# Reordering of the attention pipeline's steps on the Scalar, Tensor and Vector engines, with the output rounding moved at pass changes

A Trainium2 kernel in raw Bass, reviewed for correctness before it was run.

## The reference

~~~python
import numpy as np
import jax
import jax.numpy as jnp
def _softmax(x, axis=-1):
    return jax.nn.softmax(x, axis=axis)
def _gelu(x):
    return jax.nn.gelu(x, approximate=True)
def _silu(x):
    return jax.nn.silu(x)
def _sigmoid(x):
    return jax.nn.sigmoid(x)
def _layernorm(x, axis=-1, eps=1e-05):
    m = jnp.mean(x, axis=axis, keepdims=True)
    v = jnp.var(x, axis=axis, keepdims=True)
    return (x - m) / jnp.sqrt(v + eps)
def _scatter_add(tgt, idx, src, axis=0):
    return tgt.at[idx].add(src)
def _segment_sum(src, seg, n):
    return jax.ops.segment_sum(src, seg, n)
kernel_name = 'mk_flamingo_gated_d1_seqx_r4_3f2243'
def setup_inputs(seed: int=0):
    np.random.seed(seed)
    _w = jnp.asarray
    def _rec_inputs():
        import jax
        import jax.numpy as jnp
        _rk = jax.random.key(seed)
        x = -4.161e-06 + 1 * jax.random.normal(jax.random.fold_in(_rk, 1), (8, 112, 512), jnp.float32)
        _lenS = 112 - jax.random.randint(jax.random.fold_in(_rk, 7), (8,), 0, max(1, 112 // 4) + 1, jnp.int32)
        _lenS2 = 375 - jax.random.randint(jax.random.fold_in(_rk, 8), (8,), 0, max(1, 375 // 4) + 1, jnp.int32)
        _ctx_2048P = jax.random.normal(jax.random.fold_in(_rk, 11), (8, 16, 512), jnp.float32)
        _ctx_2048c = jax.random.dirichlet(jax.random.fold_in(_rk, 511), 0.3 * jnp.ones((16,), jnp.float32), (8, 375))
        _ctx_2048t = jnp.einsum('bsk,bkd->bsd', _ctx_2048c, _ctx_2048P)
        _ctx_2048t = _ctx_2048t * jax.lax.rsqrt(jnp.mean(jnp.square(_ctx_2048t)) + 1e-12) * 0.953939
        ctx_2048 = -0.000192764 + 0.999654 * (_ctx_2048t + 0.3 * jax.random.normal(jax.random.fold_in(_rk, 611), (8, 375, 512), jnp.float32))
        _g = jax.random.normal(jax.random.fold_in(_rk, 9001), (2, 1), jnp.float32)
        _g = jnp.sign(_g) * jnp.maximum(jnp.abs(_g), 1.0) + (_g == 0) * 1.0
        g_xattn = _g[0]
        g_ffn = _g[1]
        return (x, ctx_2048, g_xattn, g_ffn)
    x, ctx_2048, g_xattn, g_ffn = _rec_inputs()
    def _L0_xattn_setup():
        import jax, jax.numpy as jnp
        import numpy as np
        FP8_MAX = 448.0
        EPS = 1e-05
        def _fp8_roundtrip(x):
            return x.astype(jnp.float8_e4m3fn).astype(jnp.float32)
        def _div_clamp_fp8(x, scale):
            y = jnp.clip(x.astype(jnp.float32) / scale, -FP8_MAX, FP8_MAX)
            y = y.astype(jnp.bfloat16).astype(jnp.float32)
            return _fp8_roundtrip(y)
        def _ln(x, w, b):
            mu = jnp.mean(x, axis=-1, keepdims=True)
            var = jnp.mean(jnp.square(x - mu), axis=-1, keepdims=True)
            return (x - mu) * jax.lax.rsqrt(var + EPS) * w + b
        def _fp8_linear_pertensor(x, wq, w_scale, in_scale):
            xq = _div_clamp_fp8(x, in_scale)
            return jnp.einsum('bsi,oi->bso', xq * in_scale, wq) * w_scale
        def _gqa(q, k, v):
            scale = 1.0 / np.sqrt(q.shape[-1])
            scores = jnp.einsum('bsghd,btgd->bghst', q, k) * scale
            p = jax.nn.softmax(scores, axis=-1)
            return jnp.einsum('bghst,btgd->bsghd', p, v)
        key = jax.random.key(seed)
        ks = jax.random.split(key, 8)
        B, S, SC, H, NH, G, D = (2, 512, 128, 512, 16, 8, 128)
        def qw(k, out_f, in_f):
            w = jax.random.normal(k, (out_f, in_f), jnp.float32) * 0.02
            sc = jnp.max(jnp.abs(w)) / FP8_MAX
            return (_fp8_roundtrip(w / sc), sc.astype(jnp.float32))
        wq, wq_s = qw(ks[0], NH * D, H)
        wqx, wqx_s = qw(ks[1], NH * D, H)
        wk, wk_s = qw(ks[2], G * D, H)
        wv, wv_s = qw(ks[3], G * D, H)
        wproj, wp_s = qw(ks[4], H, 2 * NH * D)
        return {'hidden_states': jax.random.normal(ks[5], (B, S, H), jnp.float32), 'cond': jax.random.normal(ks[6], (B, SC, H), jnp.float32), 'ln_w': jnp.ones((H,), jnp.float32), 'ln_b': jnp.zeros((H,), jnp.float32), 'wq': wq, 'wq_scale': wq_s, 'q_in_scale': jnp.full((H,), 0.05, jnp.float32), 'wqx': wqx, 'wqx_scale': wqx_s, 'qx_in_scale': jnp.full((H,), 0.05, jnp.float32), 'wk': wk, 'wk_scale': wk_s, 'k_in_scale': jnp.full((H,), 0.05, jnp.float32), 'wv': wv, 'wv_scale': wv_s, 'v_in_scale': jnp.full((H,), 0.05, jnp.float32), 'w_kv_x': jax.random.normal(ks[7], (2 * G * D, H), jnp.float32) * 0.02, 'qln_w': jnp.ones((D,), jnp.float32), 'qln_b': jnp.zeros((D,), jnp.float32), 'kln_w': jnp.ones((D,), jnp.float32), 'kln_b': jnp.zeros((D,), jnp.float32), 'qxln_w': jnp.ones((D,), jnp.float32), 'qxln_b': jnp.zeros((D,), jnp.float32), 'kxln_w': jnp.ones((D,), jnp.float32), 'kxln_b': jnp.zeros((D,), jnp.float32), 'wproj': wproj, 'proj_w_scale': wp_s, 'proj_in_scale': jnp.asarray(0.05, jnp.float32), 'proj_smooth': jnp.full((2 * NH * D,), 0.05, jnp.float32)}
    _L0_xattn_all = _L0_xattn_setup()
    _L0_xattn_in = {k: v for k, v in _L0_xattn_all.items() if k in ('ln_w', 'ln_b', 'wq', 'wq_scale', 'q_in_scale', 'wqx', 'wqx_scale', 'qx_in_scale', 'wk', 'wk_scale', 'k_in_scale', 'wv', 'wv_scale', 'v_in_scale', 'w_kv_x', 'qln_w', 'qln_b', 'kln_w', 'kln_b', 'qxln_w', 'qxln_b', 'kxln_w', 'kxln_b', 'wproj', 'proj_w_scale', 'proj_in_scale', 'proj_smooth')}
    del _L0_xattn_all
    def _L0_ffn_setup():
        import jax, jax.numpy as jnp
        import numpy as np
        B, T, D = (4, 512, 512)
        E = 8
        K = 2
        F = 2048 // (E // 2)
        key = jax.random.key(seed)
        ks = jax.random.split(key, 5)
        s_in = 1.0 / np.sqrt(D)
        s_mid = 1.0 / np.sqrt(F)
        x = jax.random.normal(ks[0], (B, T, D), dtype=jnp.float32)
        Wr = jax.random.normal(ks[1], (D, E), dtype=jnp.float32) * s_in
        Wg = jax.random.normal(ks[2], (E, D, F), dtype=jnp.float32) * s_in
        Wu = jax.random.normal(ks[3], (E, D, F), dtype=jnp.float32) * s_in
        Wd = jax.random.normal(ks[4], (E, F, D), dtype=jnp.float32) * s_mid
        return {'x': x, 'Wr': Wr, 'Wg': Wg, 'Wu': Wu, 'Wd': Wd}
    _L0_ffn_all = _L0_ffn_setup()
    _L0_ffn_in = {k: v for k, v in _L0_ffn_all.items() if k in ('Wr', 'Wg', 'Wu', 'Wd')}
    del _L0_ffn_all
    return {'x': x, 'ctx_2048': ctx_2048, 'g_xattn': g_xattn, 'g_ffn': g_ffn, 'L0_xattn_ln_w': _L0_xattn_in['ln_w'], 'L0_xattn_ln_b': _L0_xattn_in['ln_b'], 'L0_xattn_wq': _L0_xattn_in['wq'], 'L0_xattn_wq_scale': _L0_xattn_in['wq_scale'], 'L0_xattn_q_in_scale': _L0_xattn_in['q_in_scale'], 'L0_xattn_wqx': _L0_xattn_in['wqx'], 'L0_xattn_wqx_scale': _L0_xattn_in['wqx_scale'], 'L0_xattn_qx_in_scale': _L0_xattn_in['qx_in_scale'], 'L0_xattn_wk': _L0_xattn_in['wk'], 'L0_xattn_wk_scale': _L0_xattn_in['wk_scale'], 'L0_xattn_k_in_scale': _L0_xattn_in['k_in_scale'], 'L0_xattn_wv': _L0_xattn_in['wv'], 'L0_xattn_wv_scale': _L0_xattn_in['wv_scale'], 'L0_xattn_v_in_scale': _L0_xattn_in['v_in_scale'], 'L0_xattn_w_kv_x': _L0_xattn_in['w_kv_x'], 'L0_xattn_qln_w': _L0_xattn_in['qln_w'], 'L0_xattn_qln_b': _L0_xattn_in['qln_b'], 'L0_xattn_kln_w': _L0_xattn_in['kln_w'], 'L0_xattn_kln_b': _L0_xattn_in['kln_b'], 'L0_xattn_qxln_w': _L0_xattn_in['qxln_w'], 'L0_xattn_qxln_b': _L0_xattn_in['qxln_b'], 'L0_xattn_kxln_w': _L0_xattn_in['kxln_w'], 'L0_xattn_kxln_b': _L0_xattn_in['kxln_b'], 'L0_xattn_wproj': _L0_xattn_in['wproj'], 'L0_xattn_proj_w_scale': _L0_xattn_in['proj_w_scale'], 'L0_xattn_proj_in_scale': _L0_xattn_in['proj_in_scale'], 'L0_xattn_proj_smooth': _L0_xattn_in['proj_smooth'], 'L0_ffn_Wr': _L0_ffn_in['Wr'], 'L0_ffn_Wg': _L0_ffn_in['Wg'], 'L0_ffn_Wu': _L0_ffn_in['Wu'], 'L0_ffn_Wd': _L0_ffn_in['Wd']}
def reference(x, ctx_2048, g_xattn, g_ffn, L0_xattn_ln_w, L0_xattn_ln_b, L0_xattn_wq, L0_xattn_wq_scale, L0_xattn_q_in_scale, L0_xattn_wqx, L0_xattn_wqx_scale, L0_xattn_qx_in_scale, L0_xattn_wk, L0_xattn_wk_scale, L0_xattn_k_in_scale, L0_xattn_wv, L0_xattn_wv_scale, L0_xattn_v_in_scale, L0_xattn_w_kv_x, L0_xattn_qln_w, L0_xattn_qln_b, L0_xattn_kln_w, L0_xattn_kln_b, L0_xattn_qxln_w, L0_xattn_qxln_b, L0_xattn_kxln_w, L0_xattn_kxln_b, L0_xattn_wproj, L0_xattn_proj_w_scale, L0_xattn_proj_in_scale, L0_xattn_proj_smooth, L0_ffn_Wr, L0_ffn_Wg, L0_ffn_Wu, L0_ffn_Wd):
    import jax
    import jax.numpy as jnp
    def _L0_xattn_ref(hidden_states, cond, ln_w, ln_b, wq, wq_scale, q_in_scale, wqx, wqx_scale, qx_in_scale, wk, wk_scale, k_in_scale, wv, wv_scale, v_in_scale, w_kv_x, qln_w, qln_b, kln_w, kln_b, qxln_w, qxln_b, kxln_w, kxln_b, wproj, proj_w_scale, proj_in_scale, proj_smooth):
        import jax, jax.numpy as jnp
        import numpy as np
        FP8_MAX = 448.0
        EPS = 1e-05
        def _fp8_roundtrip(x):
            return x.astype(jnp.float8_e4m3fn).astype(jnp.float32)
        def _div_clamp_fp8(x, scale):
            y = jnp.clip(x.astype(jnp.float32) / scale, -FP8_MAX, FP8_MAX)
            y = y.astype(jnp.bfloat16).astype(jnp.float32)
            return _fp8_roundtrip(y)
        def _ln(x, w, b):
            mu = jnp.mean(x, axis=-1, keepdims=True)
            var = jnp.mean(jnp.square(x - mu), axis=-1, keepdims=True)
            return (x - mu) * jax.lax.rsqrt(var + EPS) * w + b
        def _fp8_linear_pertensor(x, wq, w_scale, in_scale):
            xq = _div_clamp_fp8(x, in_scale)
            return jnp.einsum('bsi,oi->bso', xq * in_scale, wq) * w_scale
        def _gqa(q, k, v):
            scale = 1.0 / np.sqrt(q.shape[-1])
            scores = jnp.einsum('bsghd,btgd->bghst', q, k) * scale
            p = jax.nn.softmax(scores, axis=-1)
            return jnp.einsum('bghst,btgd->bsghd', p, v)
        b, s, _ = hidden_states.shape
        sc = cond.shape[1]
        d = qln_w.shape[0]
        nh = wq.shape[0] // d
        g = wk.shape[0] // d
        hpg = nh // g
        ln_out = _ln(hidden_states, ln_w, ln_b)
        q = _fp8_linear_pertensor(ln_out, wq, wq_scale, q_in_scale).reshape(b, s, g, hpg, d)
        q = _ln(q, qln_w, qln_b)
        k = _fp8_linear_pertensor(ln_out, wk, wk_scale, k_in_scale).reshape(b, s, g, d)
        k = _ln(k, kln_w, kln_b)
        v = _fp8_linear_pertensor(ln_out, wv, wv_scale, v_in_scale).reshape(b, s, g, d)
        core = _gqa(q, k, v).reshape(b, s, nh * d)
        qx = _fp8_linear_pertensor(ln_out, wqx, wqx_scale, qx_in_scale).reshape(b, s, g, hpg, d)
        qx = _ln(qx, qxln_w, qxln_b)
        kvx = jnp.einsum('bsi,oi->bso', cond, w_kv_x)
        kx, vx = jnp.split(kvx, 2, axis=-1)
        kx = _ln(kx.reshape(b, sc, g, d), kxln_w, kxln_b)
        vx = vx.reshape(b, sc, g, d)
        xout = _gqa(qx, kx, vx).reshape(b, s, nh * d)
        cat = jnp.concatenate([core, xout], axis=-1)
        catq = _div_clamp_fp8(cat, proj_smooth)
        return jnp.einsum('bsi,oi->bso', catq, wproj) * (proj_in_scale * proj_w_scale)
    def _L0_ffn_ref(x, Wr, Wg, Wu, Wd):
        import jax, jax.numpy as jnp
        import numpy as np
        B, T, D = (4, 512, 512)
        E = 8
        K = 2
        F = 2048 // (E // 2)
        probs = jax.nn.softmax(x @ Wr, axis=-1)
        topk_w, topk_idx = jax.lax.top_k(probs, K)
        topk_w = topk_w / jnp.sum(topk_w, axis=-1, keepdims=True)
        output = jnp.zeros_like(x)
        for i in range(E):
            sel = topk_idx == i
            w_i = jnp.sum(topk_w * sel.astype(x.dtype), axis=-1, keepdims=True)
            h = jax.nn.silu(x @ Wg[i]) * (x @ Wu[i])
            e_out = h @ Wd[i]
            output = output + w_i * e_out
        return output
    x = x + jnp.tanh(g_xattn[0]) * _L0_xattn_ref(_layernorm(x, axis=-1), ctx_2048, L0_xattn_ln_w, L0_xattn_ln_b, L0_xattn_wq, L0_xattn_wq_scale, L0_xattn_q_in_scale, L0_xattn_wqx, L0_xattn_wqx_scale, L0_xattn_qx_in_scale, L0_xattn_wk, L0_xattn_wk_scale, L0_xattn_k_in_scale, L0_xattn_wv, L0_xattn_wv_scale, L0_xattn_v_in_scale, L0_xattn_w_kv_x, L0_xattn_qln_w, L0_xattn_qln_b, L0_xattn_kln_w, L0_xattn_kln_b, L0_xattn_qxln_w, L0_xattn_qxln_b, L0_xattn_kxln_w, L0_xattn_kxln_b, L0_xattn_wproj, L0_xattn_proj_w_scale, L0_xattn_proj_in_scale, L0_xattn_proj_smooth)
    x = x + jnp.tanh(g_ffn[0]) * _L0_ffn_ref(_layernorm(x, axis=-1), L0_ffn_Wr, L0_ffn_Wg, L0_ffn_Wu, L0_ffn_Wd)
    return x
_drawn_inputs = setup_inputs
def setup_inputs(seed=0):
    import zlib
    import numpy as np
    out = dict(_drawn_inputs(seed))
    spreads = {'L0_xattn_ln_w': (1.0, 0.2),
     'L0_xattn_ln_b': (0.0, 0.1),
     'L0_xattn_q_in_scale': (0.05000000074505806, 0.6),
     'L0_xattn_qx_in_scale': (0.05000000074505806, 0.6),
     'L0_xattn_k_in_scale': (0.05000000074505806, 0.6),
     'L0_xattn_v_in_scale': (0.05000000074505806, 0.6),
     'L0_xattn_qln_w': (1.0, 0.547),
     'L0_xattn_qln_b': (0.0, 0.445),
     'L0_xattn_kln_w': (1.0, 0.2),
     'L0_xattn_kln_b': (0.0, 2.0),
     'L0_xattn_qxln_w': (1.0, 0.2),
     'L0_xattn_qxln_b': (0.0, 0.362),
     'L0_xattn_kxln_w': (1.0, 0.2),
     'L0_xattn_kxln_b': (0.0, 2.0),
     'L0_xattn_proj_smooth': (0.05000000074505806, 0.2)}
    factors = {}
    for name, (base, spread) in spreads.items():
        noise = np.random.default_rng([zlib.crc32(name.encode()), seed]).standard_normal(out[name].shape)
        drawn = base * np.exp(spread * noise) if base else spread * noise
        out[name] = jnp.asarray(drawn.astype(out[name].dtype))
    for name, factor in factors.items():
        out[name] = (out[name] * factor).astype(out[name].dtype)
    return out
~~~

## The kernel before

This version passed the check below.

Parts that the change does not touch are left out, as marked.

~~~python
from contextlib import ExitStack
import concourse.bass as bass
from concourse import mybir
F32 = mybir.dt.float32
F32R = mybir.dt.float32r
BF16 = mybir.dt.bfloat16
U16 = mybir.dt.uint16
U32 = mybir.dt.uint32
ALU = mybir.AluOpType
ACT = mybir.ActivationFunctionType
AX = mybir.AxisListType.X
P = 128
B, T, D = 8, 112, 512
TC, NC = 375, 3
CT = TC // NC
KB = D // P
NH, G, HD = 16, 8, 128
HPG = NH // G
GP = 4
HP = NH // GP
NT = B * T
EX, FF = 8, 512
FB = FF // P
HALF = NT // 2
TJ = NT // P
GROUP = ((0, 4), (4, TJ))
TI = 2 * TJ + EX - 1
EPS = 1e-5
SCALE = float(HD) ** -0.5
FP8_MAX = 448.0
CQ, CQX, CK, CKX, CVX, CV = 0, 512, 1024, 1280, 1536, 1792
WC = 2048
USED = ((CQ, CQX), (CQX, CK), (CK, CKX), (CV, WC), (CKX, CV))
LNC = 1536
V_LNW, V_LNB, V_SQ, V_SQX, V_SK, V_SV = 0, 4, 8, 12, 16, 20
V_QW, V_QB, V_KW, V_KB, V_QXW, V_QXB, V_KXW, V_KXB = range(24, 32)
NV = 32
S_WQ, S_WQX, S_WK, S_WV, S_PIN, S_PW, S_GX, S_GF = range(8)
def transformer_block(nc, x, ctxT, vecs, scalars, smooth, w_in, wproj, Wr, Wg, Wu, Wd, out):
    catd = nc.dram_tensor("cat_scratch", (GP * B, P, 8 * T), BF16)
    cat_w = catd.ap() if hasattr(catd, "ap") else catd
    normed = nc.dram_tensor("normed_rows", (NT, D), F32).ap()
    with ExitStack() as top:
        def sb(ctx, name, shape, dt=F32):
            return ctx.enter_context(nc.sbuf_tensor(name, shape, dt))
        def ps(ctx, name, shape, dt=F32):
            return ctx.enter_context(nc.psum_tensor(name, shape, dt))
        def sem(ctx, name):
            return ctx.enter_context(nc.semaphore(name))
# ... lines 50 to 58 left out
        cat_load = [sem(top, f"cat_load{r}") for r in range(2)]
        results = Results(top, sb, sem, cat_w)
        with ExitStack() as c:
            xq = sb(c, "xq", [P, 4, KB, NT], BF16)
# ... lines 63 to 69 left out
            with ExitStack() as c1:
                attention(nc, c1, sb, ps, sem, ctxT, wproj, cat_w, vec, ident, mhalf, epst, xq, smi,
                          weights, shared, wp_load, cat_load, results)
        with ExitStack() as c:
            wr = sb(c, "wr", [P, KB, EX])
# ... lines 75 to 79 left out
            with ExitStack() as c2:
                projection(nc, c2, sb, ps, sem, x, wproj, cat_w, (Wg, Wu, Wd), Wr, ident, mhalf,
                           proj_scale, wr, x1, p_lg, lg_rdy, shared, wp_load, cat_load, results, ffn, normed, out, kept)
            with ExitStack() as c3:
                experts(nc, c3, sb, ps, sem, (Wg, Wu, Wd), gate, ident, p_lg, lg_rdy, shared, results.held, ffn,
                        normed, kept, out)
class CentredWeights:
# ... lines 87 to 107 left out
    def centre(self, act, g, k, part):
# ... lines 109 to 112 left out
        for h in range(4 * part, 4 * part + 4):
            cols = self.raw[:, block_k, h * HD:(h + 1) * HD].rearrange("p a b -> p (a b)")
            mean = self.mean[:, block_k, h:h + 1].rearrange("p a b -> p (a b)")
            if h < CKX // HD:
                n = 0 if h < CQX // HD else 1 if h < CK // HD else 2
                act.activation(cols, cols, ACT.Identity, bias=mean, scale=self.wsc[:, n, block_k])
            else:
                act.activation(cols, cols, ACT.Identity, bias=mean)
        if part == 2:
            cols = self.raw[:, block_k, CV:WC].rearrange("p a b -> p (a b)")
            act.activation(cols, cols, ACT.Copy, scale=self.wsc[:, 3, block_k]).then_inc(self.cen, 1)
class SplitWeights:
    def __init__(self, c, sb, sem):
# ... lines 126 to 142 left out
class Results:
    def __init__(self, c, sb, sem, catd):
        self.catd = catd
        self.held = sb(c, "results", [P, 3 * 8 * T], BF16)
        self.y, self.e, self.cat = (self.held[:, k * 8 * T:(k + 1) * 8 * T] for k in range(3))
        self.ya_done = sem(c, "ya_done")
        self.rnd = sem(c, "rnd_chain")
        self.ct_done = sem(c, "ct_done")
        self.stored = sem(c, "cat_out")
    def exponents(self, v, t):
        y, e = self.y, self.e
        v.wait_ge(self.ya_done, 2 * (t + 1) + 2)
# ... lines 155 to 159 left out
        v.tensor_scalar(e[:, :], e[:, :], 2.0 ** -6, 1.5 * 2.0 ** 4, ALU.max, ALU.mult).then_inc(self.rnd, 1)
    def rounded(self, v, t):
        v.wait_ge(self.rnd, 4 * t + 3)
        v.tensor_tensor(self.y[:, :], self.y[:, :], self.e[:, :], ALU.add).then_inc(self.rnd, 1)
# ... lines 164 to 173 left out
def quantise_inputs(nc, c, sb, ps, sem, x, vecs, scalars, smooth, vec, scal, gate, proj_scale,
                    ident, mhalf, epst, xq, smi, weights):
    LAG = 3
    NORMS = []
# ... lines 178 to 182 left out
    N = len(NORMS)
# ... lines 184 to 240 left out
    def _(act):
# ... lines 242 to 244 left out
        for i, (_, j) in enumerate(NORMS):
            act.wait_ge(rstd_done, i + 1)
            act.activation(xs[:, j, :], xs[:, j, :], ACT.Identity, bias=shift[:, i:i + 1],
                           scale=rstd[:, i:i + 1]).then_inc(normed, 1)
        for n in range(2 * KB):
            k, (lo, hi) = n % KB, GROUP[n // KB]
            act.wait_ge(tr_done, n + 1)
            act.activation(hT[:, k, lo * P:hi * P], pt[:, n % 4, 0:(hi - lo) * P], ACT.Identity,
                           bias=vec[:, V_LNB + k:V_LNB + k + 1],
                           scale=vec[:, V_LNW + k:V_LNW + k + 1]).then_inc(hT_done, 1)
        act.wait_ge(hT_done, 2 * KB)
        act.wait_ge(inv_done, 1)
        for n in range(4):
            if n >= 2:
                act.wait_ge(round_done, n - 1)
            for k in range(KB):
                last = act.activation(yq[:, n % 2, k, :], hT[:, k, :], ACT.Copy, scale=inv[:, n, k:k + 1])
            last.then_inc(y_done, 1)
            if n >= 1:
# ... lines 264 to 334 left out
def lin(pos):
    return B * pos[0] + pos[1]
def before(pos):
    g, u = pos
    return (g, u - 1) if u > 0 else (g - 1, B - 1)
# ... lines 340 to 355 left out
FIRST = (0, 0)
def attention(nc, c, sb, ps, sem, ctxT, wproj, catd, vec, ident, mhalf, epst, xq, smi,
              weights, shared, wp_load, cat_load, results):
    w_raw, w_cen = weights.raw, weights.cen
    w_hi = sb(c, "w_hi", [P, KB, WC], F32R)
# ... lines 361 to 387 left out
    pcrossT = sb(c, "pcrossT", [P, NC, HP, T])
    yb = results.y
    p_proj = ps(c, "p_proj", [P, 2, 512])
    p_tr = ps(c, "p_tr", [P, 2, 512])
# ... lines 392 to 417 left out
    ou_rdy = sem(c, "ou_rdy")
    ya_done, cat_out = results.ya_done, results.stored
    dv = sem(c, "dve_chain1")
    block = c.enter_context(nc.Block())
    def passes(eng, step):
        step(FIRST, None, 0, "first", None)
        for gp in range(GP - 1):
            for u in range(1, B):
                k = u - 2 if 2 <= u < 2 + KB else None
                step((gp, u), (gp, u - 1), gp + 1, {TJ - 1: "queries", B - 1: "keys"}.get(u), k)
            step((gp + 1, 0), (gp, B - 1), gp + 1, "new", None)
        for u in range(1, B):
            step((GP - 1, u), (GP - 1, u - 1), None, None, None)
# ... lines 431 to 437 left out
    def _(sp):
# ... lines 439 to 449 left out
        for gp in range(GP):
            s0 = gp * B
            for b in range(2):
                for k in range(NC):
                    load_c(s0 + b, b, k)
                if gp > 0:
                    results.store(sp, s0 + b - 2)
            if gp + 1 < GP:
                load_w(gp + 1)
# ... lines 459 to 467 left out
            with sp.Fori(2, B) as b:
                for k in range(NC):
                    load_c(s0 + b, b, k)
                results.store(sp, s0 + b - 2)
        results.store(sp, GP * B - 2)
    @block.gpsimd
    def _(pool):
# ... lines 475 to 477 left out
        def rstd(s, j):
# ... lines 479 to 486 left out
            if j >= 3:
                pool.wait_ge(ln_done, st_no(before(s), j))
            elif s is not FIRST:
                pool.wait_ge(ln_done, st_no(tile_before(s), j))
            pool.tensor_tensor(rs[0:rows, lo:hi], va[0:rows, lo:hi], mhalf[0:rows, lo:hi],
                               ALU.pow).then_inc(rs_done, 1)
        def c_low(s, k):
            pool.wait_ge(ch_done, 3 * (lin(s) + 1) + k + 1)
            pool.wait_ge(pj_rdy, pj_no(before(s), 3 + k))
            pool.tensor_tensor(flat(c_lo[:, k, :, :]), flat(c_raw[:, k, :, :]),
                               flat(c_hi[:, k, :, :]).bitcast(F32), ALU.subtract).then_inc(cl_done, 1)
        def w_low(g, n):
            pool.wait_ge(wh_done[n], g + 1)
            split_low(pool, n).then_inc(wl_done[n], 1)
        def step(s, t, g, change, k):
            if change == "first":
                w_low(g, 2)
                w_low(g, 3)
            if s is None:
                return
# ... lines 507 to 522 left out
    def _(act):
# ... lines 524 to 535 left out
        def c_high(s, k):
            act.wait_ge(c_in_done[k], 16 * (lin(s) + 1))
            act.wait_ge(pj_rdy, pj_no(before(s), 3 + k))
            act.activation(flat(c_hi[:, k, :, :]), flat(c_raw[:, k, :, :]), ACT.Copy).then_inc(ch_done, 1)
        def squares(s, j, n):
            if j == 2:
                act.wait_ge(rd_done, rd_no(s, 0))
            elif s is not FIRST:
                act.wait_ge(rd_done, rd_no(tile_before(s), 2 - j))
            act.activation(sq[:, j % 2, 0:n], p_proj[:, j % 2, 0:n], ACT.Square,
                           scale=float(HD) ** -0.5).then_inc(pj_done, 1)
        def summed_squares(s, j):
            act.wait_ge(va_done, st_no(before(s), j))
            col = STAT[j][1]
            for h in range(2):
                last = act.activation(sqx[0:CT, j - 3, h * HD:(h + 1) * HD], p_proj[0:CT, j % 2, h * HD:(h + 1) * HD], ACT.Square,
                                      scale=float(HD) ** -0.5, accum_out=ss[0:CT, col + h:col + h + 1])
            last.then_inc(pj_done, 1)
        def take(s, j):
            bank, par = p_proj[:, j % 2, :], s[1] % 2
            act.wait_ge(pj_rdy, pj_no(s, j))
            if j >= 3:
                act.wait_ge(tr_rdy, tr_no(before(s), 4))
            elif has_tile(s) and s is not FIRST:
                act.wait_ge(tr_rdy, tr_no(tile_before(s), j))
            if j < 2:
                act.activation((nq, nqx)[j][:, :], bank, ACT.Copy)
                squares(s, j, 512)
            elif j == 2:
                act.wait_ge(ou_rdy, 2 * lin(s))
                own = act.activation(val[0:T, par, :], bank[0:T, 256:512], ACT.Copy)
                if has_tile(s):
                    act.activation(nk[:, :], bank[:, 0:256], ACT.Copy)
                    squares(s, j, 256)
                else:
                    own.then_inc(pj_done, 1)
            else:
                act.activation(nkx[0:CT, j - 3, :], bank[0:CT, 0:256], ACT.Copy)
                act.activation(valx[0:CT, par, j - 3, :], bank[0:CT, 256:512], ACT.Copy)
                summed_squares(s, j)
        def turned(t, n):
            act.wait_ge(tr_rdy, tr_no(t, n))
            if n in (0, 2):
                act.wait_ge(ss_rdy, lin(t) + 1)
            else:
                act.wait_ge(sx_rdy, 4 * lin(t) + 4)
            w, b = ((V_QW, V_QB), (V_QXW, V_QXB), (V_KW, V_KB), (V_KXW, V_KXB), (V_KXW, V_KXB))[n]
            w, b = vec[:, w:w + 1], vec[:, b:b + 1]
            if n >= 3:
                act.activation(kxT[:, n - 3, :], turn_bank(n)[:, 0:TC], ACT.Identity, bias=b,
                               scale=w).then_inc(t_done, 1)
                return
            heads = (4, 4, 2)[n]
            src = turn_bank(n)[:, 0:heads * P].rearrange("p (h t) -> p h t", t=P)
            dst, u = (qT, qxT, kT)[n], t[1]
            own = T - (P - T) * u
            act.activation(dst[:, u % 2, :, T - own:T], src[:, :, 0:own], ACT.Identity, bias=b, scale=w)
            act.activation(dst[:, 1 - u % 2, :, 0:P - own], src[:, :, own:P], ACT.Identity, bias=b,
                           scale=w).then_inc(t_done, 1)
        def exp_self(t):
            act.wait_ge(ms_done, lin(t) + 2)
            act.wait_ge(tr_rdy, tr_no(before(t), 5))
            act.wait_ge(ns_done, lin(t) + 1)
            for h in range(HP):
                last = act.activation(pself[0:T, h, :], p_self[0:T, h * T:(h + 1) * T], ACT.Exp,
                                      bias=nmax[0:T, h:h + 1], accum_out=lsum[0:T, h:h + 1])
            last.then_inc(es_done, 1)
        def exp_cross(t, h):
            act.wait_ge(mx_done, 4 * (lin(t) + 1) + h + 1)
            act.wait_ge(tr_rdy, tr_no(before(t), 6 + h))
            act.wait_ge(nx_done, 4 * lin(t) + h + 1)
            act.activation(pcross[0:T, h, :], p_cross[0:T, h % 2, 0:TC], ACT.Exp,
                           bias=nmax[0:T, 4 + h:5 + h], accum_out=lsum[0:T, 4 + h:5 + h]).then_inc(ex_done, 1)
        def last_step(s, t, g, change):
            turned(t, 0)
            turned(t, 1)
            take(s, 2)
            turned(t, 2)
            c_high(s, 1)
            if change == "keys": w_high(g, 2, change)
            turned(t, 3)
            take(s, 3)
            exp_self(t)
            exp_cross(t, 0)
            exp_cross(t, 1)
            turned(t, 4)
            c_high(s, 2)
            if change == "keys": w_high(g, 3, change)
            take(s, 4)
            exp_cross(t, 2)
            exp_cross(t, 3)
            take(s, 5)
        def step(s, t, g, change, k):
            A, Q = s is not None and change != "first", t is not None
            Qt = Q and has_tile(t)
            if A and not has_tile(s):
                return last_step(s, t, g, change)
            if change == "new": w_high(g, 4, change)
            if Qt: turned(t, 0)
            if A: take(s, 0)
            if Qt: turned(t, 1)
            if Qt: turned(t, 2)
            if A: c_high(s, 0)
            if Q: turned(t, 3)
            if A: take(s, 1)
            if A: c_high(s, 1)
            if Q: exp_self(t)
            if Q: exp_cross(t, 0)
            if Q: exp_cross(t, 1)
            if Q: turned(t, 4)
            if A: take(s, 2)
            if A: c_high(s, 2)
            if A: take(s, 3)
            if Q: exp_cross(t, 2)
            if Q: exp_cross(t, 3)
            if k is not None: weights.centre(act, g, k, 0)
            if change == "queries": w_high(g, 0, change)
            if A: take(s, 4)
            if k is not None: weights.centre(act, g, k, 1)
            if k is not None: weights.centre(act, g, k, 2)
            if change == "queries": w_high(g, 1, change)
            if A and s[1] == TJ - 1: c_high((s[0], B - 1), 0)
            if A: take(s, 5)
            if change == "first":
                for n in range(len(USED)):
                    w_high(g, n, change)
                for j in range(3):
                    c_high(s, j)
                for j in range(6):
                    take(s, j)
        passes(act, step)
    @block.tensor
    def _(pe):
        pe.sem_inc(pj_rdy, PJ0)
        pe.sem_inc(tr_rdy, TR0)
        pe.sem_inc(ss_rdy, 1)
        pe.sem_inc(sx_rdy, 4)
        pe.sem_inc(ou_rdy, 2)
        def split_ready(g, n):
            pe.wait_ge(wh_done[n], g + 1)
            pe.wait_ge(wl_done[n], g + 1)
        def of_tokens(out, n, rows, lo, w):
# ... lines 678 to 682 left out
        def project(s, j, g=None):
            pe.wait_ge(pj_done, pj_no(s, j) - 2)
            bank = p_proj[:, j % 2, :]
            if j == 0 or not has_tile(s):
                pe.wait_ge(xqs_done, lin(s) + 1)
            if j < 2:
                if g is not None: split_ready(g, j)
                m = of_tokens(bank, j, P, (CQ, CQX)[j], 512)
            elif j == 2:
                if has_tile(s):
                    if g is not None: split_ready(g, 2)
                    of_tokens(bank[:, 0:256], 2, P, CK, 256)
                if g is not None: split_ready(g, 3)
                m = of_tokens(bank[0:T, 256:512], 3, T, CV, 256)
            else:
                ch = j - 3
                if g is not None and ch == 0: split_ready(g, 4)
                pe.wait_ge(ch_done, 3 * (lin(s) + 1) + ch + 1)
                pe.wait_ge(cl_done, 3 * (lin(s) + 1) + ch + 1)
# ... lines 702 to 707 left out
        def bank_free(t, n):
# ... lines 709 to 712 left out
            elif n >= 7:
                pe.wait_ge(pt_done, 5 * (lin(t) + 1) + n - 6)
            elif n < 6 and not has_tile(t):
                pe.wait_ge(pt_done, 5 * lin(t) + n)
            else:
                pe.wait_ge(t_done, td_no(t, {2: 0, 4: 1, 5: 2, 6: 4}[n]))
        def turn(t, n):
# ... lines 720 to 729 left out
            m.then_inc(tr_rdy, 1)
        def score_self(t):
            pe.wait_ge(t_done, td_no(t if has_tile(t) else before(t), 2))
            pe.wait_ge(es_done, lin(t) + 1)
            par = t[1] % 2
# ... lines 735 to 747 left out
                m = pe.transpose(p_tr[0:T, 0, h * T:(h + 1) * T], pself[0:T, h, :], ident[0:T, 0:T])
            m.then_inc(tr_rdy, 1)
        def turn_cross(t, h):
            pe.wait_ge(nx_done, 4 * (lin(t) + 1) + h + 1)
            bank_free(t, 6 + h)
            for k in range(NC):
                m = pe.transpose(p_tr[0:CT, 1 - h % 2, k * T:(k + 1) * T], pcross[0:T, h, k * CT:(k + 1) * CT],
                                 ident[0:T, 0:T])
            m.then_inc(tr_rdy, 1)
        def outputs(t, g):
            par = t[1] % 2
            pe.wait_ge(pt_done, 5 * (lin(t) + 1) + (3, 5)[g])
            pe.wait_ge(pj_done, pj_no(t, 5))
            pe.wait_ge(ya_done, 2 * (lin(t) + 1) + g)
            pe.matmul(p_out[:, 0:HPG * T], val[0:T, par, g * P:(g + 1) * P],
                      flat(pselfT[0:T, HPG * g:HPG * (g + 1), :]), start=True, stop=True)
            for k in range(NC):
                m = pe.matmul(p_out[:, HPG * T:2 * HPG * T], valx[0:CT, par, k, g * P:(g + 1) * P],
                              flat(pcrossT[0:CT, k, HPG * g:HPG * (g + 1), :]),
                              start=(k == 0), stop=(k == NC - 1))
            m.then_inc(ou_rdy, 1)
        def last_step(s, t):
            turn(t, 0)
            turn(t, 1)
            project(s, 2)
            turn(t, 2)
            project(s, 3)
            turn(t, 3)
            score_self(t)
            score_cross(t, 0)
            score_cross(t, 1)
            turn(t, 4)
            project(s, 4)
            turn_self(t)
            turn_cross(t, 0)
            score_cross(t, 2)
            turn_cross(t, 1)
            score_cross(t, 3)
            project(s, 5)
            turn_cross(t, 2)
            turn_cross(t, 3)
            outputs(t, 0)
            outputs(t, 1)
        def step(s, t, g, change, k):
            A, Q = s is not None, t is not None
            Qt = Q and has_tile(t)
            if A and not has_tile(s):
                return last_step(s, t)
            if change not in ("first", "new"):
                g = None
            if A: project(s, 0, g)
            if Qt: turn(t, 0)
            if Qt: turn(t, 1)
            if A: project(s, 1, g)
            if Qt: turn(t, 2)
            if Q: turn(t, 3)
            if A: project(s, 2, g)
            if Q: score_self(t)
            if Q: score_cross(t, 0)
            if Q: score_cross(t, 1)
            if Q: turn(t, 4)
            if A: project(s, 3, g)
            if Q: turn_self(t)
            if Q: turn_cross(t, 0)
            if Q: score_cross(t, 2)
            if Q: turn_cross(t, 1)
            if Q: score_cross(t, 3)
            if A: project(s, 4)
            if Q: outputs(t, 0)
            if Q: turn_cross(t, 2)
            if Q: turn_cross(t, 3)
            if A: project(s, 5)
            if Q: outputs(t, 1)
        passes(pe, step)
    @block.vector
    def _(v):
        v.sem_inc(ln_done, ST0)
        v.sem_inc(pt_done, 5)
        v.sem_inc(ms_done, 1)
        v.sem_inc(ns_done, 1)
        v.sem_inc(mx_done, 4)
        v.sem_inc(nx_done, 4)
        v.sem_inc(ya_done, 2)
        CH = 5
        def smooth_of(g):
            v.wait_ge(ya_done, 2 * B * g + 2)
            v.tensor_copy(smg[:, :], smi[:, bass.ds(g, 1), :].rearrange("p a b -> p (a b)"))
        def w_low(g, n):
            v.wait_ge(wh_done[n], g + 1)
            split_low(v, n).then_inc(wl_done[n], 1)
        def w_low_half(g, n, half):
            v.wait_ge(wh_done[n], g + 1)
            (lo, hi), ks = USED[n], slice(2 * half, 2 * half + 2)
            last = v.tensor_tensor(w_lo[:, ks, lo:hi], w_raw[:, ks, lo:hi], w_hi[:, ks, lo:hi].bitcast(F32),
                                   ALU.subtract)
            if half == 1:
                last.then_inc(wl_done[n], 1)
        def inputs(s):
            u = s[1]
            v.wait_ge(pj_rdy, pj_no(before(s), 2))
            if has_tile(s):
                for n in range(3):
                    v.tensor_copy(xqs[:, n, :, :], xq[:, n, :, u * P:(u + 1) * P])
            v.tensor_copy(xqs[:, 3, :, 0:T], xq[:, 3, :, u * T:(u + 1) * T]).then_inc(xqs_done, 1)
        def sums(s, j):
            rows, lo, hi = STAT[j]
            v.wait_ge(pj_done, pj_no(s, j))
            if s is not FIRST:
                v.wait_ge(va_done, st_no(tile_before(s), j))
            v.tensor_reduce(ss[0:rows, lo:hi],
                            sq[0:rows, j % 2, 0:(hi - lo) * HD].rearrange("p (h d) -> p h d", d=HD),
                            AX, ALU.add).then_inc(rd_done, 1)
        def scale(s, j):
            rows, lo, hi = STAT[j]
            v.wait_ge(rs_done, st_no(s, j))
            buf = (nq[:, :], nqx[:, :], nk[:, :], nkx[0:CT, 0, :], nkx[0:CT, 1, :], nkx[0:CT, 2, :])[j]
            buf = buf.rearrange("p (h d) -> p h d", d=HD)
            v.tensor_tensor(buf, buf, rs[0:rows, lo:hi].unsqueeze(2).to_broadcast([rows, hi - lo, HD]),
                            ALU.mult).then_inc(ln_done, 1)
        def max_self(t):
            v.wait_ge(ss_rdy, lin(t) + 2)
            v.wait_ge(es_done, lin(t) + 1)
            v.tensor_reduce(nmax[0:T, 0:HP], p_self[0:T, 0:HP * T].rearrange("p (h d) -> p h d", d=T),
                            AX, ALU.max, negate=True).then_inc(ms_done, 1)
        def norm_self(t):
            v.wait_ge(es_done, lin(t) + 2)
            v.wait_ge(tr_rdy, tr_no(before(t), 5))
            v.reciprocal(linv[0:T, 0:HP], lsum[0:T, 0:HP]).then_inc(dv, 1)
            v.wait_ge(dv, CH * lin(t) + 1)
            v.tensor_tensor(pself[0:T, :, :], pself[0:T, :, :],
                            linv[0:T, 0:HP].unsqueeze(2).to_broadcast([T, HP, T]), ALU.mult).then_inc(ns_done, 1)
        def max_cross(t, h):
            v.wait_ge(sx_rdy, 4 * (lin(t) + 1) + h + 1)
            v.wait_ge(ex_done, 4 * lin(t) + h + 1)
            v.tensor_reduce(nmax[0:T, 4 + h:5 + h], p_cross[0:T, h % 2, 0:TC], AX, ALU.max,
                            negate=True).then_inc(mx_done, 1)
        def norm_cross(t, h):
            v.wait_ge(ex_done, 4 * (lin(t) + 1) + h + 1)
            v.reciprocal(linv[0:T, 4 + h:5 + h], lsum[0:T, 4 + h:5 + h]).then_inc(dv, 1)
            v.wait_ge(dv, CH * lin(t) + 2 + h)
            v.tensor_scalar(pcross[0:T, h, :], pcross[0:T, h, :], linv[0:T, 4 + h:5 + h], None,
                            ALU.mult).then_inc(nx_done, 1)
        def take_self(t):
            v.wait_ge(tr_rdy, tr_no(t, 5))
            v.wait_ge(ou_rdy, 2 * lin(t) + 2)
            v.tensor_copy(flat(pselfT[0:T, :, :]), p_tr[0:T, 0, 0:HP * T]).then_inc(pt_done, 1)
        def take_cross(t, h):
            v.wait_ge(tr_rdy, tr_no(t, 6 + h))
            v.wait_ge(ou_rdy, 2 * lin(t) + 2)
            v.tensor_copy(pcrossT[0:CT, :, h, :],
                          p_tr[0:CT, 1 - h % 2, 0:NC * T].rearrange("p (k t) -> p k t", k=NC)).then_inc(pt_done, 1)
        def smoothed(t, g):
            v.wait_ge(ou_rdy, 2 * (lin(t) + 1) + g + 1)
            v.tensor_tensor(yb[:, g * 4 * T:(g + 1) * 4 * T].rearrange("p (a t) -> p a t", t=T),
                            p_out[:, 0:4 * T].rearrange("p (a t) -> p a t", t=T),
                            smg[:, 4 * g:4 * g + 4].unsqueeze(2).to_broadcast([P, 4, T]),
                            ALU.mult).then_inc(ya_done, 1)
        def last_step(s, t, g, change):
            if change == "keys": w_low_half(g, 1, 0)
            max_self(t)
            max_cross(t, 0)
            max_cross(t, 1)
            norm_self(t)
            norm_cross(t, 0)
            norm_cross(t, 1)
            take_self(t)
            take_cross(t, 0)
            max_cross(t, 2)
            scale(s, 3)
            take_cross(t, 1)
            max_cross(t, 3)
            norm_cross(t, 2)
            norm_cross(t, 3)
            if change == "keys": inputs((s[0] + 1, 0))
            scale(s, 4)
            take_cross(t, 2)
            take_cross(t, 3)
            smoothed(t, 0)
            if change == "keys": w_low_half(g, 1, 1)
            if change == "keys": w_low(g, 2)
            smoothed(t, 1)
            scale(s, 5)
            if change == "keys":
                w_low(g, 3)
            else:
                results.exponents(v, lin(t))
                results.rounded(v, lin(t))
        def step(s, t, g, change, k):
            A, Q = s is not None and change != "first", t is not None
            if A and not has_tile(s):
                return last_step(s, t, g, change)
            if A: sums(s, 0)
            if change == "new": w_low(g, 4)
            if A: sums(s, 1)
            if change == "new": results.exponents(v, lin(before(t)))
            if Q: max_self(t)
            if A: scale(s, 0)
            if Q: max_cross(t, 0)
            if Q: max_cross(t, 1)
            if Q: norm_self(t)
            if Q: norm_cross(t, 0)
            if Q: norm_cross(t, 1)
            if change == "new": results.rounded(v, lin(before(t)))
            if Q: take_self(t)
            if A: sums(s, 2)
            if Q: take_cross(t, 0)
            if Q: max_cross(t, 2)
            if A: scale(s, 1)
            if Q: take_cross(t, 1)
            if Q: max_cross(t, 3)
            if A: scale(s, 2)
            if Q: norm_cross(t, 2)
            if Q: norm_cross(t, 3)
            if A: inputs((s[0], s[1] + 1))
            if Q: smoothed(t, 0)
            if Q: take_cross(t, 2)
            if Q: take_cross(t, 3)
            if A: scale(s, 3)
            if Q: smoothed(t, 1)
            if A: scale(s, 4)
            if change is None and g is not None and s[1] <= KB: weights.means(v, g, s[1] - 1)
            if change == "queries": w_low(g, 0)
            if A: scale(s, 5)
            if Q and A: results.exponents(v, lin(t))
            if Q and A: results.rounded(v, lin(t))
            if change == "new": smooth_of(g)
            if change == "first":
                w_low(g, 0)
                w_low(g, 1)
                w_low(g, 4)
                smooth_of(g)
                for j in range(6):
                    if j < 3:
                        sums(s, j)
                    if j > 0:
                        scale(s, j - 1)
                    if j == 3:
                        inputs((s[0], s[1] + 1))
                scale(s, 5)
        inputs(FIRST)
        passes(v, step)
STAT = ((P, 0, 4), (P, 4, 8), (P, 8, 10), (CT, 10, 12), (CT, 12, 14), (CT, 14, 16))
def projection(nc, c, sb, ps, sem, x, wproj, catd, W, Wr, ident, mhalf, proj_scale,
               wr, x1, p_lg, lg_rdy, shared, w_load, cat_load, results, ffn, normed, out, kept):
    NB = 8
    w_raw = shared[:, 0:4 * D].rearrange("p (r d) -> p r d", r=4)
    w_hi = sb(c, "p_hi", [P, 2, D], F32R)
    w_lo = sb(c, "p_lo", [P, 2, D], F32R)
    odd = sb(c, "p_cat", [P, B, NB * T], BF16)
    cat = (cat_tile(shared), odd[:, :, :])
    catr = sb(c, "p_catr", [P, 2, NT], F32R)
    xs = normed_rows(shared)
    xT = normed_channels(shared)
    st = sb(c, "st1", [P, TJ, 6])
    mv = sb(c, "mv1", [P, TJ, 2])
    rstd = sb(c, "rstd1", [P, TJ])
    shift = sb(c, "shift", [P, TJ])
    acc = ps(c, "p_acc", [P, TJ, D])
    x_in = sem(c, "x_in_p")
    wr_in = sem(c, "wr_in")
    hi_done = sem(c, "ph_done")
    lo_done = sem(c, "pl_done")
    cr_done = sem(c, "cr_done")
    mm_done = sem(c, "pm_done")
    acc_done = sem(c, "acc_done")
    x1_done = sem(c, "x1_done")
    bn_done = sem(c, "bn_done")
    ag_done = sem(c, "ag_done")
    stat_done = sem(c, "stat_done1")
    rstd_pow = sem(c, "rstd_pow")
    rstd_done = sem(c, "rstd_done1")
    norm_done = sem(c, "norm_done1")
    tr_done = sem(c, "tr_done1")
    xT_done = sem(c, "xT_done")
    block = c.enter_context(nc.Block())
    N = 2 * NB
    @block.sync
    def _(sp):
        def load_cat(i, r):
            sp.dma_start(cat[r], catd[(2 * i + r) * B:(2 * i + r + 1) * B].rearrange("b p n -> p b n")
# ... lines 1028 to 1033 left out
        for n in range(4, N):
            load_w(0, n)
            if n == 5:
                results.store(sp, GP * B - 1)
            if n == 7:
                sp.dma_start(x1[:, :, :], x.rearrange("b t d -> (b t) d").rearrange("(j p) d -> p j d", p=P)
                             ).then_inc(x_in, 16)
                sp.dma_start(wr[:, :, :], Wr.rearrange("(k p) e -> p k e", p=P)).then_inc(wr_in, 16)
        for n in range(N):
            if n % NB == 0:
                sp.wait_ge(cr_done, N + NB * (n // NB + 1))
                if n == NB:
                    sp.wait_ge(results.stored, 16 * (GP * B + 1))
                load_cat(1, n // NB)
            load_w(1, n)
# ... lines 1049 to 1069 left out
    def _(act):
# ... lines 1071 to 1083 left out
        for j in range(TJ):
            act.wait_ge(rstd_done, j + 1)
            act.activation(xs[:, j, :], x1[:, j, :], ACT.Identity, bias=shift[:, j:j + 1],
                           scale=rstd[:, j:j + 1]).then_inc(norm_done, 1)
            if j >= 1:
                channels(j - 1)
        channels(TJ - 1)
    @block.tensor
    def _(pe):
# ... lines 1093 to 1097 left out
        def block_of(n, j, first=False, last=False):
            for part, w in enumerate((w_hi, w_lo)):
                m = pe.matmul(acc[:, j, :], catr[:, n % 2, j * P:(j + 1) * P], w[:, n % 2, :],
                              start=(first and part == 0), stop=(last and part == 1), skip_group_check=True)
            return m
        for i in range(GP // 2):
            for n in range(N if i == 0 else N - 2):
                ready(i, n)
                for j in range(TJ):
                    m = block_of(n, j, first=(i == 0 and n == 0))
                m.then_inc(mm_done, 1)
        ready(GP // 2 - 1, N - 2)
# ... lines 1110 to 1129 left out
    def _(v):
        v.sem_inc(lo_done, N)
        v.sem_inc(cr_done, N)
        for i in range(GP // 2):
            for n in range(N):
                if i == 0 and n == 2:
                    results.exponents(v, GP * B - 1)
                    results.rounded(v, GP * B - 1)
                r, j = n // NB, n % NB
                v.wait_ge(cat_load[r], 16 * (i + 1))
# ... lines 1140 to 1162 left out
def experts(nc, c, sb, ps, sem, W, gate, ident, p_lg, lg_rdy, shared, spare, ffn, normed, kept, out):
    hi, lo, l_done = ffn.hi, ffn.lo, ffn.l_done
    CH = 2 * TJ
# ... lines 1166 to 1320 left out
    def _(act):
# ... lines 1322 to 1351 left out
        def result(i):
# ... lines 1353 to 1355 left out
            if i >= 2:
                act.wait_ge(added, 16 * (i - 1))
            act.activation(y[:, i % 2, :], pd[:, :], ACT.Copy, scale=gate_of[:, 0, i:i + 1]).then_inc(y_done, 1)
        rows_high(0)
        rows_low(0)
# ... lines 1361 to 1374 left out
    def _(pe):
# ... lines 1376 to 1420 left out
        def products(bank, a_hi, a_lo, n, at, ks):
            for k in ks:
                for m in range(3):
                    a, w = ((a_hi, hi), (a_hi, lo), (a_lo, hi))[m]
                    mm = pe.matmul(bank[:, :], a[:, k * P:(k + 1) * P],
                                   w[n][:, bass.ds(at + k, 1), :].rearrange("p a f -> p (a f)"),
                                   start=(k == 0 and m == 0), stop=(k == KB - 1 and m == 2))
            return mm
        def weights_of(i):
# ... lines 1430 to 1465 left out
    def _(v):
# ... lines 1467 to 1564 left out
        def split(e, n, done):
            v.wait_ge(ffn.load[n], 16 * (e + 1))
            if done is not None:
                v.wait_ge((g_rdy, u_rdy, dn_rdy)[n], done)
            v.tensor_copy(ffn.slot(hi, e, n), flat(ffn.raw[n][:, :, :])).then_inc(ffn.h_done[n], 1)
# ... lines 1570 to 1584 left out
def kernel(**inputs):
    import numpy as np
    import concourse.bacc as bacc
    from concourse.bass_utils import run_bass_kernel_spmd
    a = {k: np.asarray(v) for k, v in inputs.items()}
    L = "L0_xattn_"
    def channels(v):
# ... lines 1592 to 1614 left out
    for name, v in arrays.items():
        v = np.ascontiguousarray(v)
        feed[f"in_{name}"] = v
        args.append(nc.dram_tensor(f"in_{name}", v.shape, mybir.dt.from_np(v.dtype), kind="ExternalInput").ap())
    o = nc.dram_tensor("out_0", (B, T, D), F32, kind="ExternalOutput").ap()
    transformer_block(nc, *args, o)
    r = run_bass_kernel_spmd(nc, [feed], core_ids=[0])
    return r.results[0]["out_0"]
~~~

## The change

The change reorders independent work inside each attention step so that the softmax chain of the previous tile runs before the statistics and scaling of the new one. On the Vector engine, `sums` 1 and 2, `scale` and `inputs` move behind maxima, normalisations and transposed-probability copies. The fp8 rounding of a tile is postponed from the crowded "queries" step to "keys", and to a later point in "new". The Scalar engine takes the first cross projection after the first exponentials in `last_step`, and the Tensor engine issues the last self scores before the turn of the cross keys.

~~~diff
--- before.py
+++ after.py
@@ -613,13 +613,13 @@
             turned(t, 2)
             c_high(s, 1)
             if change == "keys": w_high(g, 2, change)
             turned(t, 3)
-            take(s, 3)
             exp_self(t)
             exp_cross(t, 0)
             exp_cross(t, 1)
             turned(t, 4)
+            take(s, 3)
             c_high(s, 2)
             if change == "keys": w_high(g, 3, change)
             take(s, 4)
             exp_cross(t, 2)
@@ -799,11 +799,12 @@
             if Qt: turn(t, 0)
             if Qt: turn(t, 1)
             if A: project(s, 1, g)
             if Qt: turn(t, 2)
+            if not A: score_self(t)
             if Q: turn(t, 3)
             if A: project(s, 2, g)
-            if Q: score_self(t)
+            if A and Q: score_self(t)
             if Q: score_cross(t, 0)
             if Q: score_cross(t, 1)
             if Q: turn(t, 4)
             if A: project(s, 3, g)
@@ -906,8 +907,9 @@
             if change == "keys": w_low_half(g, 1, 0)
             max_self(t)
             max_cross(t, 0)
             max_cross(t, 1)
+            if change == "keys": results.rounded(v, lin(before(t)))
             norm_self(t)
             norm_cross(t, 0)
             norm_cross(t, 1)
             take_self(t)
@@ -917,18 +919,18 @@
             take_cross(t, 1)
             max_cross(t, 3)
             norm_cross(t, 2)
             norm_cross(t, 3)
-            if change == "keys": inputs((s[0] + 1, 0))
-            scale(s, 4)
             take_cross(t, 2)
             take_cross(t, 3)
             smoothed(t, 0)
+            if change == "keys": inputs((s[0] + 1, 0))
+            scale(s, 4)
             if change == "keys": w_low_half(g, 1, 1)
-            if change == "keys": w_low(g, 2)
             smoothed(t, 1)
             scale(s, 5)
             if change == "keys":
+                w_low(g, 2)
                 w_low(g, 3)
             else:
                 results.exponents(v, lin(t))
                 results.rounded(v, lin(t))
@@ -937,29 +939,29 @@
             if A and not has_tile(s):
                 return last_step(s, t, g, change)
             if A: sums(s, 0)
             if change == "new": w_low(g, 4)
-            if A: sums(s, 1)
-            if change == "new": results.exponents(v, lin(before(t)))
             if Q: max_self(t)
-            if A: scale(s, 0)
             if Q: max_cross(t, 0)
             if Q: max_cross(t, 1)
+            if change == "new": results.exponents(v, lin(before(t)))
             if Q: norm_self(t)
             if Q: norm_cross(t, 0)
             if Q: norm_cross(t, 1)
-            if change == "new": results.rounded(v, lin(before(t)))
             if Q: take_self(t)
-            if A: sums(s, 2)
+            if A: sums(s, 1)
             if Q: take_cross(t, 0)
             if Q: max_cross(t, 2)
-            if A: scale(s, 1)
+            if A: scale(s, 0)
             if Q: take_cross(t, 1)
             if Q: max_cross(t, 3)
-            if A: scale(s, 2)
+            if A: sums(s, 2)
             if Q: norm_cross(t, 2)
             if Q: norm_cross(t, 3)
+            if A: scale(s, 1)
+            if A: scale(s, 2)
             if A: inputs((s[0], s[1] + 1))
+            if change == "new": results.rounded(v, lin(before(t)))
             if Q: smoothed(t, 0)
             if Q: take_cross(t, 2)
             if Q: take_cross(t, 3)
             if A: scale(s, 3)
@@ -968,9 +970,9 @@
             if change is None and g is not None and s[1] <= KB: weights.means(v, g, s[1] - 1)
             if change == "queries": w_low(g, 0)
             if A: scale(s, 5)
             if Q and A: results.exponents(v, lin(t))
-            if Q and A: results.rounded(v, lin(t))
+            if Q and A and change != "queries": results.rounded(v, lin(t))
             if change == "new": smooth_of(g)
             if change == "first":
                 w_low(g, 0)
                 w_low(g, 1)
~~~

## The check

The check is the build for the chip, then a run in the instruction-level simulator with its race detector on. The run must end, and the outputs must be finite and agree with the reference within bounds. The ways it can end:

A. it passes
B. a data race: two accesses to the same memory (SBUF, PSUM or DRAM) that nothing orders, a PSUM bank conflict among them
C. a semaphore race: a wait that different increments can meet, or an increment or clear that is not ordered with a wait and can change what the wait sees
D. deadlock or hang: instructions wait on each other for ever, whether the build finds the cycle, the simulator stops, or the run times out
E. NaN or inf turns up in an output or on the way
F. wrong values: finite, but they differ from the reference by more than the check allows
G. a read of memory that was never written or still holds another tile's data, or an access out of bounds
H. the build refuses the kernel: no space, an operand or instruction that the hardware rules do not allow, or a check of the builder such as low-precision accumulation
I. the chip stops the program with an error

## The review, before the run

**Rounding counts.** `rounded` waits for `4 * t + 3` on `rnd`, so `exponents(t)` and `rounded(t)` must alternate by tile.
- The "queries" step (s=(g,6), t=(g,5)) now runs only `exponents(5)`.
- "keys" (t=(g,6)) runs `rounded(before(t))`, which is tile 5.
- "new" (t=(g,7)) runs `exponents(6)`, `rounded(6)`, then `exponents(7)` and `rounded(7)`.
- The last pass has `change` None, so every tile is rounded in its own step. Tile 31 stays in `projection`.

No tile is skipped or doubled. Each `rounded` precedes the next tile's `smoothed`, which overwrites `y`.

**SP queue.** `load_c(s0+b)` precedes `store(s0+b-2)`. Postponing tile 5 therefore holds back only the loads of (g+1,0), which are first needed in "new". Postponing tile 6 holds back the loads of (g+1,1), needed one step later. The preceding store of `cat` depends only on loads whose buffers are already free. No cycle here.

**`sums(s,1)` after `take_self(t)`.** This is the main deadlock suspicion.
- `take_self` needs PE `turn_self`, which follows `project(s, 3)`. That needs `cl_done` from pool `c_low(s,0)` and `pj_done` of `take(s,1)`.
- `squares(s,1)` waits only for the previous tile's `sums`. `squares(s,2)` waits for `sums(s,0)`, which still leads the step.
- The pool's step body is not shown. If it ran `rstd(s,1)` before `c_low(s,0)`, the ring would close.
- ACT issues `c_high(s,0)` before `take(s,1)`, so the natural pool order is `rstd(s,0)`, `c_low(s,0)`, `rstd(s,1)`, which is safe.
- `sums(s,2)` now follows `max_cross(t,3)`. That needs `score_cross(t,3)`, which PE issues before `project(s,4)`, so a late `c_low(s,1)` is still safe.

**ACT `last_step`.** `take(s,3)` moves after `turned(t,4)`. Its guard on `tr_no(before(s), 4)` is then already met. `p_proj` bank 1 is held longer, but only `project(s,5)` rewrites it, after `pj_done` of j=3. `project(s,4)` uses bank 0 and, of the takes, needs only `take(s,2)`. `exp_self` and the first two `exp_cross` depend on DVE maxima that precede everything moved. Safe.

**PE `if not A: score_self(t)`.** This fires only in the drain step, since "first" has s set. It waits for the previous tile's transposed keys and queries and for `es_done`, all produced a step earlier. Safe.

**DVE "keys".** `inputs((g+1,0))`, `scale(s,4)` and `w_low(g,2)` are consumed only from the next step on. `ln_done` still counts j=3,4,5 in order. `wh_done` orders the low weights. Safe.

**Statistics buffers.** `sums` 0, 1, 2 and `scale` 0 to 5 keep their order, so `rd_done` and `ln_done` still name the same events. The `sq` halves are rewritten only after `rd_done`.

**Least trusted place: `y` in "new".** Previously `rounded` stood before `take_self`. A chain through `pt_done`, `outputs` and `ou_rdy` therefore ordered its read of `y` before `smoothed(t,0)` wrote `y`.
- Now `rounded` comes directly before `smoothed(t, 0)`, after `take_cross(t,1)`. `outputs(t,0)` can finish without it.
- Only DVE program order separates the last read of `y` (the final subtract is not shown) from the new write.
- The VectorE page of the Trainium skill reports stale same-engine read-after-write, and the kernel guards that case with `dv` and `rnd`. This case is write-after-read on an in-order engine, where the earlier reads come first.
- `smooth_of` guards a similar case with `ya_done`, which leaves doubt whether the detector counts it.
- The add's own write of `y` should be finished by the subtract's wait on `rnd`, so write-after-write is closed.

**Numerics, shapes, space.** Operands, shapes and allocations are unchanged, and no new uninitialised read appears.

Chances: A 0.51, B 0.31, C 0.01, D 0.13, E 0.005, F 0.02, G 0.005, H 0.005, I 0.005.

Forecast: A

## The result

The version failed with a data race.

~~~text
RaceCondition: Single-core race (core 0)
WRITE(results) without proper synchronization with prior op READ(results) which is DVE instruction #434, but this WRITE is only synchronized with DVE instructions through #433.
Prior Instruction I-10929 : DVE TensorTensor wait:S[cat_out]>=112 out=[dt.bfloat16@results_set+1792:[[2688, 128], [1, 896]]] in=[dt.bfloat16@results_set:[[2688, 128], [1, 896]], dt.bfloat16@results_set+896:[[2688, 128], [1, 896]]] op=AluOpType.subtract  update:S[ct_done]++1
Current Instruction I-10931 : DVE TensorTensor wait:S[ou_rdy]>=17 out=[dt.bfloat16@results_set:[[2688, 128], [1, 448]]] in=[dt.float32@p_out_set:[[512, 128], [1, 448]], dt.float32@smg_set:[[8, 128], [1, 4], [0, 112]]] op=AluOpType.mult  update:S[ya_done]++1
~~~

## The repair

A later version passed the same check. Against the failing version:

~~~diff
--- before.py
+++ after.py
@@ -893,18 +893,20 @@
             v.wait_ge(ou_rdy, 2 * lin(t) + 2)
             v.tensor_copy(flat(pselfT[0:T, :, :]), p_tr[0:T, 0, 0:HP * T]).then_inc(pt_done, 1)
         def take_cross(t, h):
             v.wait_ge(tr_rdy, tr_no(t, 6 + h))
             v.wait_ge(ou_rdy, 2 * lin(t) + 2)
             v.tensor_copy(pcrossT[0:CT, :, h, :],
                           p_tr[0:CT, 1 - h % 2, 0:NC * T].rearrange("p (k t) -> p k t", k=NC)).then_inc(pt_done, 1)
         def smoothed(t, g):
             v.wait_ge(ou_rdy, 2 * (lin(t) + 1) + g + 1)
+            if lin(t) > 0:
+                v.wait_ge(results.ct_done, lin(t))
             v.tensor_tensor(yb[:, g * 4 * T:(g + 1) * 4 * T].rearrange("p (a t) -> p a t", t=T),
                             p_out[:, 0:4 * T].rearrange("p (a t) -> p a t", t=T),
                             smg[:, 4 * g:4 * g + 4].unsqueeze(2).to_broadcast([P, 4, T]),
                             ALU.mult).then_inc(ya_done, 1)
         def last_step(s, t, g, change):
             if change == "keys": w_low_half(g, 1, 0)
             max_self(t)
             max_cross(t, 0)
             max_cross(t, 1)
~~~

## Why

**The fault.** In the "new" step the change moves `results.rounded(v, lin(before(t)))` from before `take_self(t)` to directly before `smoothed(t, 0)`. The last instruction of `rounded` reads `y`, and `smoothed(t, 0)` overwrites the first half of `y`. After the move, no semaphore tells the Vector engine that the read has completed before the write.

**Which tile.**
- The write waits for `ou_rdy` at 17. From `2 * (lin(t) + 1) + g + 1` with g = 0, lin(t) is 7, so t is (0, 7). That is the first "new" step.
- The prior read is the subtract with two `results` inputs, at offsets 0 and 896, and output at 1792. With T = 112, 8·T is 896, so these are `y`, `e` and `cat`.
- `rounded` is called there for `before(t)`, tile 6.
- The write covers 448 columns from offset 0, which is the g = 0 half of `y`.

**What the write does know.**
- `outputs(t, 0)` on the Tensor engine waits for `pt_done` at 5·8 + 3 = 43. The preset is 5 and seven earlier tiles add 35. The last three increments are therefore `take_self(t)`, `take_cross(t, 0)` and `take_cross(t, 1)`.
- All three now stand before `rounded` in Vector order. So this wait carries Vector progress only to `take_cross(t, 1)`, which is before the subtract.
- The `rnd` chain inside `rounded` should order the subtract behind the add (the subtract's wait is in the lines left out). This fits the message: synchronised through #433, while the read is #434.

**Why the old order passed.** `rounded` stood before `take_self(t)`, whose `pt_done` increment comes after the subtract. `outputs(t, 0)` waits for that increment, so `ou_rdy` carried the completion back to the Vector engine.

**Why the other moved call is not reported.** In "keys", `rounded` stands before `norm_self`. The wait on `dv` there observes a reciprocal issued after the subtract. `smoothed(t, 1)` in "new" is also covered: `outputs(t, 1)` waits for `take_cross(t, 2)` and `take_cross(t, 3)`, which come after `rounded`.

**The repair.** Two lines are added in `smoothed`: `if lin(t) > 0:` and `v.wait_ge(results.ct_done, lin(t))`. The message shows that the subtract itself increments `ct_done`.
- For t = (0, 7) the wait is for 7. Tiles 0 to 6 give one increment each, so the seventh is the subtract in question. This assumes that no preset of `ct_done` stands in the lines left out.
- Every earlier tile has been rounded by then. Tile 5 is rounded in "keys" and tile 6 in "new", both ahead of the matching `smoothed` in Vector order. The wait therefore adds no cycle among Vector instructions.
- It waits for the completion of the read, so it is real ordering and does not merely hide the report.
- `lin(t) > 0` leaves out tile 0, which has no earlier tile.
- The wait is redundant for g = 1, and in the steps where a later Vector completion has already been observed.

The failing diff's other reorderings stay as they were in the version that passed. They had no part in the failure.

**Not settled.** The message holds one report, so the failing run does not show whether later "new" steps would be reported too. The same lines run there. Moving `rounded` back before `take_self(t)` would restore the old order as well (not run).

## On a chip

Harm on a chip is neither shown nor excluded. The Trainium skill's VectorE page says the next operation waits until the pipe has emptied after the last input is consumed, and the stale results it reports are reads after writes; it also says that an operation which is not held starts earlier, and no page measures a write after a read between two instructions of this engine.

## The review in hindsight

The review named the right place and gave B 0.31, but chose A. It traced correctly that `outputs(t,0)` can finish without `rounded` and that "Only DVE program order separates the last read of `y`" from the new write.

The step that went wrong was: "This case is write-after-read on an in-order engine, where the earlier reads come first." That assumed the detector accepts program order within one engine for this kind of hazard.

The printed code argued against it. In `smooth_of`, the Vector engine overwrites `smg`, which in the printed lines only its own `smoothed` reads. It still waits with `v.wait_ge(ya_done, 2 * B * g + 2)`, and that wait serves no other engine there. The review cited this line, yet treated it as a doubt when it was the kernel's own precedent. The rest of its trace, on the rounding counts and the deadlock suspicions, is consistent with the repaired version's pass.

## What to carry to other kernels

When instructions are reordered on one engine, look for orderings that came for free from a semaphore path through another engine. Moving a read past the last increment on that path can leave only program order, and here the race detector rejected that even for a write after a read. For each buffer written again, find the wait that proves its last reader has completed. If a kernel already guards same-engine reuse elsewhere, check that a new reuse is guarded as well.
